# A change to a kernel

A Trainium2 kernel in raw Bass. Each change is traced through the code before it is run; then its result is given, and at the end why.

## The inputs

From the reference program:

~~~python
kernel_name = 'mk_adaln_ffn_d2_seqx_r8_b6c822'
~~~

The reference program's inputs, by name, type and shape:

~~~text
x: float32 [8, 256, 128]
cond_64: float32 [8, 64]
mask_BxS_bf1: bool [8, 256]
L0_cond_g_norm: float32 [128]
L0_cond_Wq: float32 [128, 1024]
L0_cond_Wkv: float32 [128, 128]
L0_cond_q_scale: float32 [64]
L0_cond_k_scale: float32 [64]
L0_cond_null_attn_bias: float32 [16]
L0_cond_w0: float32 [1, 128]
L0_cond_b0: float32 [128]
L0_cond_g0: float32 [128]
L0_cond_w1: float32 [128, 128]
L0_cond_b1: float32 [128]
L0_cond_g1: float32 [128]
L0_cond_w2: float32 [128, 16]
L0_cond_b2: float32 [16]
L0_cond_Wout: float32 [1024, 128]
L0_cond_g_out: float32 [128]
L0_ffn_Wr: float32 [128, 8]
L0_ffn_rb: float32 [8]
L0_ffn_W1: float32 [8, 128, 256]
L0_ffn_W2: float32 [8, 256, 128]
L0_ffn_W3: float32 [8, 128, 256]
L0_ffn_Ws1: float32 [128, 256]
L0_ffn_Ws2: float32 [256, 128]
L0_ffn_Ws3: float32 [128, 256]
L1_cond_wt: float32 [8, 128]
L1_cond_wg: float32 [8, 64]
L1_cond_w_gate: float32 [8, 128, 64]
L1_cond_w_up: float32 [8, 128, 64]
L1_cond_w_down: float32 [8, 64, 128]
L1_cond_sw_gate: float32 [128, 128]
L1_cond_sw_up: float32 [128, 128]
L1_cond_sw_down: float32 [128, 128]
L1_ffn_attn_mask: bool [512, 512]
L1_ffn_Wg: float32 [128, 16]
L1_ffn_Wq: float32 [16, 128, 64]
L1_ffn_bq: float32 [16, 64]
L1_ffn_Wkv: float32 [16, 128, 128]
L1_ffn_bkv: float32 [16, 128]
L1_ffn_Wo: float32 [16, 64, 128]
L1_ffn_bo: float32 [128]
L1_ffn_ln_g: float32 [128]
L1_ffn_ln_b: float32 [128]
~~~

## The kernel

This version passes the check below. Parts that the changes do not touch are left out, as marked.

~~~python
from contextlib import ExitStack
import concourse.bass as bass
from concourse import mybir
F32 = mybir.dt.float32
F32R = mybir.dt.float32r
BF16 = mybir.dt.bfloat16
U8 = mybir.dt.uint8
ALU = mybir.AluOpType
ACT = mybir.ActivationFunctionType
AX = mybir.AxisListType.X
P = 128
B, S, D = 8, 256, 128
T = S // P
HEADS, DH = 16, 64
PAIRS = HEADS // 2
GROUPS = HEADS // 4
E = 8
HID = 256
HC = HID // P
# ... lines 20 to 26 left out
SPLIT = [("wq", HEADS * DH), ("wkv", 2 * DH), ("wr", E), ("wt", E), ("w3", X0 * HID), ("w1", X0 * HID),
         ("mg", X1 * P), ("mu", X1 * P)]
NSPLIT = sum(n for _, n in SPLIT)
HEAD = 2 * E + HEADS * DH + 2 * DH
# ... lines 31 to 33 left out
DOWN = [("w2", X0 * HC * D), ("wout", PAIRS * D), ("wd", X1 * D)]
NDOWN = sum(n for _, n in DOWN)
ROWS = [("w0", D), ("b0", D), ("g0", D), ("b1", D), ("g1", D), ("nk", P), ("nv", P), ("cond", B * DH)]
NROWS = sum(n for _, n in ROWS)
KROWS = [("null_bias", HEADS), ("rb", E), ("ln_g", D), ("ln_b", D), ("nv_row", DH)]
NKROWS = sum(n for _, n in KROWS)
COLS = ["g_norm", "q_scale", "k_scale", "g_out", "b2", "pos0", "pos1"]
MATS = [("w1m", D), ("w2m", HEADS), ("wg", E), ("ident", P)]
NMATS = sum(n for _, n in MATS)
KT = S + 2
# ... lines 44 to 52 stand in the diff
LEAD = 3
D_ALL = ["YT", "LOG0"] + [f"D{e}" for e in range(X0)] + ["X1T", "LOG1", "WT", "WB0", "WB1", "DOWN"]
ND = len(D_ALL)
NGU = X0 + 3
# ... lines 57 to 60 left out
def offsets(parts):
    at, out = 0, {}
    for name, n in parts:
        out[name] = (at, n)
        at += n
    return out
def parts(b):
    return {"att": 0 <= b < B, "pre": b < B - 1, "moe": 1 <= b <= B, "tail": b >= 2}
FULL = {"att": True, "pre": True, "moe": True, "tail": True}
def piece_at(b, h):
    return PIECE_SLOTS.index((b, h)) if isinstance(b, int) and (b, h) in PIECE_SLOTS else None
def m_order(has):
    return [name for name, part in M_ALL if has[part]]
def m_first(b):
    if isinstance(b, int):
        return sum(len(m_order(parts(i))) for i in range(-1, b))
    return b * len(M_ALL) + sum(len(m_order(parts(i))) for i in (-1, 0)) - len(M_ALL)
def m_use(name, b, has):
    return m_first(b) + m_order(has).index(name)
# ... lines 80 to 86 stand in the diff
    eng.wait_ge(sem, value)
class Steps:
    def __init__(self, eng, sem, per):
        self.eng, self.sem, self.per = eng, sem, per
    def start(self, b):
        self.b, self.k = b, 0
    def link(self, ins):
        self.k += 1
        ins.then_inc(self.sem, 1)
        self.eng.wait_ge(self.sem, self.b * self.per + self.k)
    def end(self):
        assert self.k == self.per, (self.k, self.per)
def build(nc, x_in, mask_in, split_in, down_in, rows_in, krows_in, cols_in, mats_in, sel_dram, rel_dram, out):
    with ExitStack() as ctx:
        def sb(name, shape, dt=F32):
            return ctx.enter_context(nc.sbuf_tensor(name, shape, dt))
        def sem(name):
            return ctx.enter_context(nc.semaphore(name))
# ... lines 105 to 107 left out
        bank_pt = bank("bank_pt")
        bank_pv = bank("bank_pv")
        bank_m = bank("bank_m")
# ... lines 111 to 114 left out
        x_sb = sb("x_sb", [P, B * T, D])
        bias_all = sb("bias_all", [P, HEADS, S + 1])
        bias_b = sb("bias_b", [P, HEADS, SW])
        mask_u8 = sb("mask_u8", [P, B, S], U8)
        mask_row, idle = sb("mask_row", [P, SW]), sb("idle", [P, HEADS + 2])
        x_stat, x_mv = sb("x_stat", [P, B * T, 6]), sb("x_mv", [P, B * T, 2])
        x_var, x_rstd = sb("x_var", [P, B * T]), sb("x_rstd", [P, B * T])
        minus_half = sb("minus_half", [P, NSUM])
        kscale = sb("kscale", [P, 1])
        cond_logit = sb("cond_logit", [P, B * E])
# ... lines 125 to 127 left out
        q_raw = sb("q_raw", [P, T, HEADS * DH])
        kv_raw = sb("kv_raw", [P, T, 2 * DH])
        sq = sb("sq", [P, 2, 512])
        ss, rn = sb("ss", [P, NSUM]), sb("rn", [P, NSUM])
        qn = sb("qn", [P, T, HEADS, 2 * DH])
        kn = sb("kn", [P, T, P])
        val = sb("val", [P, T, DH])
        kT_hi, kT_lo = sb("kT_hi", [P, SW], F32R), sb("kT_lo", [P, SW], F32R)
# ... lines 136 to 144 stand in the diff
        y_var, y_rstd = sb("y_var", [P, T]), sb("y_rstd", [P, T])
        yT_hi, yT_lo = sb("yT_hi", [P, S], F32R), sb("yT_lo", [P, S], F32R)
        act_g = sb("act_g", [P, 512])
        hid = sb("hid", [P, X1 * S])
# ... lines 149 to 154 left out
        wT_lo = sb("wT_lo", [E, S], F32R)
        o_stat, o_mv = sb("o_stat", [P, T, 6]), sb("o_mv", [P, T, 2])
        o_var, o_rstd = sb("o_var", [P, T]), sb("o_rstd", [P, T])
        norm, resid = sb("norm", [P, T, D]), sb("resid", [P, T, D])
# ... lines 159 to 165 stand in the diff
        rel = prob[0:HEADS, 3, 0:REL]
        nv_rep, nk_sq, nk_scale = yn[:, 0, :], acc[:, 0, :], acc[:, 1, 0:1]
        so, do, ro, ko, mo = offsets(SPLIT), offsets(DOWN), offsets(ROWS), offsets(KROWS), offsets(MATS)
        def piece(c):
            return HEAD + c * PIECE, min(HEAD + (c + 1) * PIECE, NSPLIT)
        def hi(name, a=0, n=None):
            at, size = so[name]
            return w_hi[:, at + a:at + a + (size if n is None else n)]
        def lo(name, a=0, n=None):
            at, size = so[name]
            return w_lo[:, at + a:at + a + (size if n is None else n)]
# ... lines 177 to 186 left out
        ident = mat("ident")
        sel_in = probT[0:E].rearrange("p a s -> p (a s)")[:, 0:E // 2 * P]
        def mask_bias(engine, h):
            engine.tensor_tensor(bias_b[:, h, SB1:SB1 + S + 1], bias_all[:, h, :], mask_row[:, SB1:SB1 + S + 1], ALU.add)
            return engine.tensor_tensor(bias_b[:, h, SB0:SB0 + P + 1], bias_all[:, h, P:S + 1],
                                        mask_row[:, SB0:SB0 + P + 1], ALU.add)
        ld_small, ld_mats, ld_krows, ld_x0, ld_x = (sem(n) for n in ("ld_small", "ld_mats", "ld_krows", "ld_x0", "ld_x"))
        ld_mask, ld_down, ld_head = sem("ld_mask"), sem("ld_down"), sem("ld_head")
        ld_sel, ld_null = sem("ld_sel"), sem("ld_null")
        ld_piece = [sem(f"ld_piece{c}") for c in range(PIECES)]
        rel_stored, out_stored = sem("rel_stored"), sem("out_stored")
        bias_loaded = [sem(f"bias_loaded{g}") for g in range(GROUPS)]
        hi_split, lo_split = sem("hi_split"), sem("lo_split")
        head_hi, head_lo, sel_ready = sem("head_hi"), sem("head_lo"), sem("sel_ready")
        net_pe, net_act, net_dve, rel_ready = sem("net_pe"), sem("net_act"), sem("net_dve"), sem("rel_ready")
        set_pe, set_dve = sem("set_pe"), sem("set_dve")
        steps_norm, steps_route, steps_last = (sem(n) for n in ("steps_norm", "steps_route", "steps_last"))
        set_var, set_root = sem("set_var"), sem("set_root")
        sums_guarded, sums_rooted = sem("sums_guarded"), sem("sums_rooted")
        y_guarded, y_rooted, o_guarded, o_rooted = (sem(n) for n in ("y_guarded", "y_rooted", "o_guarded", "o_rooted"))
        sum_ready = sem("sum_ready")
        m_full, m_free, m_hi = sem("m_full"), sem("m_free"), sem("m_hi")
        d_full, d_free, d_hi = sem("d_full"), sem("d_free"), sem("d_hi")
        xn_ready, sq_ready, ss_ready = sem("xn_ready"), sem("sq_ready"), sem("ss_ready")
# ... lines 211 to 218 stand in the diff
        w_hi_ready = sem("w_hi_ready")
        diff_ready, tanh_ready, w_ready = sem("diff_ready"), sem("tanh_ready"), sem("w_ready")
        resid_ready, norm_ready = sem("resid_ready"), sem("norm_ready")
        gain_ready, out_ready = sem("gain_ready"), sem("out_ready")
# ... lines 223 to 229 left out
        def _(sp):
# ... lines 231 to 241 left out
            sp.dma_start(x_sb[:, T:B * T, :], x_v[:, T:B * T, :]).then_inc(ld_x, 16)
# ... lines 243 to 245 left out
            for g in range(GROUPS):
                band = bass.AP(rel_dram.tensor, 4 * g * REL, [[1, P], [REL, 4], [1, S]])
# ... lines 248 to 258 left out
            for m in range(B):
                store(m)
            sp.wait_ge(out_stored, 16 * B)
        @block.tensor
        def _(pe):
            def split3(dst, a_hi, a_lo, b_hi, b_lo):
                nc.tensor.matmul(dst, a_hi, b_hi, start=True, stop=False)
                nc.tensor.matmul(dst, a_lo, b_hi, start=False, stop=False)
                return nc.tensor.matmul(dst, a_hi, b_lo, start=False, stop=True)
            def take_m(name, b, has):
                wait(pe, m_free, m_use(name, b, has))
            def q_transposes(p, bq, b, has):
                take_m(f"QP{p}", b, has)
                pe.wait_ge(qn_ready, bq * GROUPS + p // 2 + 1)
                for j in range(2):
                    for t in range(T):
                        mm = nc.tensor.transpose(bank_m[:, (j * T + t) * P:(j * T + t + 1) * P], qn[:, t, 2 * p + j, :],
                                                 ident)
                mm.then_inc(m_full, 1)
            def scores(h, bq, use=None):
                if use is not None:
                    pe.wait_ge(m_free, use + 1)
                wait(pe, s_read, bq * HEADS + h - 1)
                q = qT[:, h // 2 % 2, h % 2, :]
                for t, (at, w) in enumerate(((SB0, P + 2), (SB1, S + 2))):
                    dst = bank_s[h % 2][:, at:at + w]
                    nc.tensor.matmul(dst, q[:, t * P:(t + 1) * P], kT_hi[:, at:at + w], start=True, stop=False)
                    mm = nc.tensor.matmul(dst, q[:, t * P:(t + 1) * P], kT_lo[:, at:at + w], start=False, stop=True)
                mm.then_inc(s_full, 1)
            def p_transposes(h, b):
                n = b * HEADS + h
                pe.wait_ge(p_ready, n + 1)
                wait(pe, pt_copied, n)
                p = prob[:, h % 4, :]
# ... lines 293 to 321 stand in the diff
                                              start=(j == 0), stop=(j == PAIRS - 1))
                mm.then_inc(m_full, 1)
            def x_transposes(b, has):
                take_m("XT", b, has)
                pe.wait_ge(xn_ready, b + 2)
                for t in range(T):
                    mm = nc.tensor.transpose(bank_m[:, t * P:(t + 1) * P], xn[:, t, :], ident)
                mm.then_inc(m_full, 1)
            def q_round(r, b, has):
                take_m(f"Q{r}", b, has)
                t, c = r // 2, r % 2 * 512
                split3(bank_m[:], xnT_hi[:, t * P:(t + 1) * P], xnT_lo[:, t * P:(t + 1) * P],
                       hi("wq", c, 512), lo("wq", c, 512)).then_inc(m_full, 1)
            def kv_round(b, has):
                take_m("KV", b, has)
                for t in range(T):
                    mm = split3(bank_m[:, t * P:(t + 1) * P], xnT_hi[:, t * P:(t + 1) * P],
                                xnT_lo[:, t * P:(t + 1) * P], hi("wkv"), lo("wkv"))
                mm.then_inc(m_full, 1)
            def k_transposes(b, has):
                take_m("KT", b, has)
                pe.wait_ge(kn_ready, b + 2)
                for t in range(T):
                    mm = nc.tensor.transpose(bank_m[:, t * P:(t + 1) * P], kn[:, t, :], ident)
                mm.then_inc(m_full, 1)
            def take_d(name, m):
                wait(pe, d_free, d_use(name, m))
            def tok_transposes(name, src, ready, m):
# ... lines 350 to 352 left out
                for t in range(T):
                    mm = nc.tensor.transpose(bank_d[:, t * P:(t + 1) * P], src[:, t, :], ident)
                mm.then_inc(d_full, 1)
            def logits(name, weight, m):
                take_d(name, m)
                for t in range(T):
                    mm = split3(bank_d[:, t * E:(t + 1) * E], yT_hi[:, t * P:(t + 1) * P],
                                yT_lo[:, t * P:(t + 1) * P], hi(weight), lo(weight))
                mm.then_inc(d_full, 1)
            def gate_up(k, m):
# ... lines 363 to 367 left out
                for side, (dst, read, full) in enumerate(((bank_g, g_read, g_full), (bank_u, u_read, u_full))):
                    wait(pe, read, m * NGU + k)
                    for c, (names, at) in enumerate(parts):
                        mm = split3(dst[:, c * S:(c + 1) * S], hi(names[side], at, P), lo(names[side], at, P),
                                    yT_hi[:], yT_lo[:])
                    mm.then_inc(full, 1)
            def expert_down(e, m):
                take_d(f"D{e}", m)
                pe.wait_ge(u_read, m * NGU + e + 1)
                for t in range(T):
                    for c in range(HC):
                        h0 = (e % 2) * 512 + c * S + t * P
                        mm = nc.tensor.matmul(bank_d[:, t * D:(t + 1) * D], hid[:, h0:h0 + P], dn("w2", e * HC + c),
                                              start=(c == 0), stop=(c == HC - 1))
                mm.then_inc(d_full, 1)
            def weight_transposes(m):
                take_d("WT", m)
                pe.wait_ge(w_ready, 2 * m + 2)
                for t in range(T):
                    mm = nc.tensor.transpose(bank_d[0:E, t * P:(t + 1) * P], w_tok[:, t, :], ident)
                mm.then_inc(d_full, 1)
            def weight_rows(r, m):
                take_d(f"WB{r}", m)
                for j in range(2):
                    dst, pair = bank_d[:, j * S:(j + 1) * S], sel[:, (2 * r + j) * P:(2 * r + j + 1) * P]
                    nc.tensor.matmul(dst, pair, wT_hi[:], start=True, stop=False)
                    mm = nc.tensor.matmul(dst, pair, wT_lo[:], start=False, stop=True)
                mm.then_inc(d_full, 1)
            def layer1_down(m):
                take_d("DOWN", m)
                for t in range(T):
                    for j in range(X1):
                        mm = nc.tensor.matmul(bank_d[:, t * D:(t + 1) * D], hid[:, j * S + t * P:j * S + (t + 1) * P],
                                              dn("wd", j), start=(j == 0), stop=(j == X1 - 1))
                mm.then_inc(d_full, 1)
            def turn(b, has):
                att, pre, moe, tail = (has[n] for n in ("att", "pre", "moe", "tail"))
                m, m1 = b - 1, b - 2
                for h in range(HEADS):
                    if att and h == 0:
                        q_transposes(2, b, b, has)
                    ahead = h + LEAD
                    if att and ahead < HEADS:
                        scores(ahead, b, m_use(f"QP{ahead // 2}", b, has) if ahead % 2 == 0 else None)
                    if pre and ahead >= HEADS:
# ... lines 413 to 420 stand in the diff
                    if isinstance(b, int) and b == 1 and h == 6:
                        pe.wait_ge(lo_split, PIECES)
                    if tail:
                        if h == 0:
# ... lines 425 to 429 left out
                    if pre and h == 1:
                        x_transposes(b, has)
                    if tail:
# ... lines 433 to 439 stand in the diff
                        p_transposes(h, b)
                    if moe and h == 6:
                        tok_transposes("YT", yn, yn_ready, m)
                    if att and h in PAIRS_AT:
                        q_transposes(PAIRS_AT[h], b, b, has)
                    if pre and h in FIRST_PAIRS_AT:
                        q_transposes(FIRST_PAIRS_AT[h], b + 1, b, has)
                    if tail:
                        if h in (3, 4):
                            weight_rows(h - 3, m1)
                        if h == 5:
# ... lines 451 to 471 stand in the diff
                    mm = nc.tensor.transpose(bank_pt[:, t * P:(t + 1) * P], hs[:, t, :], ident)
                mm.then_inc(net_pe, 1)
            first = parts(-1)
            pe.wait_ge(ld_mats, 16)
            hidden_transposes(0)
            x_transposes(-1, first)
            pe.wait_ge(net_dve, HT0_COPIED)
            for t in range(2):
                mm = nc.tensor.matmul(bank_pv[:, t * D:(t + 1) * D], hT[:, t * P:(t + 1) * P], mat("w1m"),
                                      start=True, stop=True)
            mm.then_inc(net_pe, 1)
            pe.wait_ge(head_lo, 1)
            for r in range(4):
                q_round(r, -1, first)
            hidden_transposes(1)
            kv_round(-1, first)
            pe.wait_ge(net_dve, HT1_COPIED)
            nc.tensor.matmul(bank_pv[0:HEADS, 0:S], mat("w2m"), hT, start=True, stop=True).then_inc(net_pe, 1)
            pe.wait_ge(ld_null, 16)
            nc.tensor.transpose(bank_s[1][:, 0:P], row("nk"), ident).then_inc(set_pe, 1)
            nc.tensor.transpose(bank_d[:, 0:P], row("nv"), ident).then_inc(set_pe, 1)
            for half, dst in enumerate((bank_u, bank_g)):
                for i in range(4):
                    b0 = (4 * half + i) * DH
                    mm = nc.tensor.transpose(dst[0:DH, i * P:(i + 1) * P], row("cond")[:, b0:b0 + DH], ident)
                mm.then_inc(set_pe, 1)
            q_transposes(0, 0, -1, first)
            k_transposes(-1, first)
            scores(0, 0, m_use("KT", -1, first))
            scores(1, 0)
            q_transposes(1, 0, -1, first)
            scores(2, 0, m_use("QP1", -1, first))
            pe.wait_ge(set_dve, COND_COPIED1)
            for b in range(B):
                mm = nc.tensor.matmul(bank_d[:, b * E:(b + 1) * E], cond_rep[:, b, :], mat("wg")[0:DH, :],
                                      start=True, stop=True)
            mm.then_inc(set_pe, 1)
            pe.wait_ge(ld_down, 16)
            for j in range(PAIRS):
                mm = nc.tensor.matmul(bank_u[:, 0:D], nv_rep, dn("wout", j), start=(j == 0), stop=(j == PAIRS - 1))
            mm.then_inc(set_pe, 1)
            for b in range(B + 2):
# ... lines 514 to 518 left out
        def _(act):
            def split_hi(c):
                act.wait_ge(ld_piece[c], 16)
                a, b = piece(c)
                nc.scalar.activation(w_hi[:, a:b], stage[c % 2][:, 0:b - a], ACT.Copy).then_inc(hi_split, 1)
            def net_tanh(layer):
                act.wait_ge(net_dve, (TANH0_IN, TANH1_IN)[layer])
                nc.scalar.activation(hs, hb, ACT.Tanh, scale=0.5).then_inc(net_act, 1)
# ... lines 527 to 533 stand in the diff
                    i = nc.scalar.activation(dst, src, ACT.Copy, scale=scale)
                return i
            def copy_q(p, bq, b, has):
                wait(act, s_full, bq * HEADS + 2 * p - 2)
                copy_m(f"QP{p}", b, has, qT[:, p % 2, :, :].rearrange("p j (t s) -> p (j t) s", t=T)).then_inc(m_free, 1)
            def q_high(g, b):
                act.wait_ge(qm_ready, (b + 1) * GROUPS + g + 1)
                nc.scalar.activation(qn[:, :, 4 * g:4 * g + 4, 0:DH].bitcast(F32R),
# ... lines 542 to 549 stand in the diff
                if r == 0:
                    wait(act, qn_ready, (b + 1) * GROUPS)
                copy_m(f"Q{r}", b, has, q_raw[:, r // 2, r % 2 * 512:(r % 2 + 1) * 512]).then_inc(m_free, 1)
            def copy_kv(b, has):
                wait(act, val_ready, b + 1)
                copy_m("KV", b, has, kv_raw[:].rearrange("p t n -> p (t n)")).then_inc(m_free, 1)
            def copy_k(b, has):
                wait(act, s_full, (b + 1) * HEADS)
                copy_m("KT", b, has, kT_hi[:, SB1:SB1 + S], kscale[:, 0:1])
                nc.scalar.activation(kT_hi[:, SB0:SB0 + P], bank_m[:, 0:P], ACT.Copy,
                                     scale=kscale[:, 0:1]).then_inc(k_hi, 1)
            def exps(h, b):
                n = b * HEADS + h
                act.wait_ge(s_read, n + 1)
                p = prob[:, h % 4, :]
# ... lines 565 to 576 stand in the diff
                wait(act, g_read, n)
                w = S if k == X0 else 512
                if k < X0:
                    i = nc.scalar.activation(act_g[:, 0:w], bank_g[:, 0:w], ACT.Tanh, scale=0.5)
# ... lines 581 to 583 left out
            def copy_hi(name, scale, m):
                act.wait_ge(d_full, d_use(name, m) + 1)
                nc.scalar.activation(yT_hi[:], bank_d[:, 0:S], ACT.Copy, scale=scale).then_inc(d_hi, 1)
            def route_tanh(i, m):
                act.wait_ge(diff_ready, 2 * m + i + 1)
                nc.scalar.activation(ldiff[:], ldiff[:], ACT.Tanh, scale=1.0 if i == 0 else 0.5).then_inc(tanh_ready, 1)
            def turn(b, has):
                att, pre, moe, tail = (has[n] for n in ("att", "pre", "moe", "tail"))
                m, m1 = b - 1, b - 2
# ... lines 593 to 600 stand in the diff
                        copy_k(b, has)
                    if moe and h == 6:
                        copy_hi("YT", col("g_out"), m)
                    if moe and h == 7:
                        route_tanh(0, m)
                    if tail:
# ... lines 607 to 610 left out
                        if h == 3:
                            act.wait_ge(d_full, d_use("WT", m1) + 1)
                            nc.scalar.activation(wT_hi[:], bank_d[0:E, 0:S], ACT.Copy).then_inc(w_hi_ready, 1)
                        if h in (1, 2, 3):
                            gate_act(X0 + h - 1, m1)
                    if moe and 6 < h < 6 + X0:
                        gate_act(h - 6, m)
                    if att:
                        copy_pt(h, b)
                    if pre and 10 <= h < 10 + GROUPS:
                        q_high(h - 10, b)
                    if att and h in PAIRS_AT:
                        copy_q(PAIRS_AT[h], b, b, has)
                    if pre and h in FIRST_PAIRS_AT:
                        copy_q(FIRST_PAIRS_AT[h], b + 1, b, has)
                    if tail and h == 5:
                        act.wait_ge(d_full, d_use("DOWN", m1) + 1)
                        wait(act, out_stored, 16 * m1)
                        nc.scalar.activation(norm[:].rearrange("p t d -> p (t d)"), bank_d[:, 0:T * D],
                                             ACT.Copy).then_inc(d_free, 1)
                    if pre and h in Q_AT:
                        copy_q_round(Q_AT[h], b, has)
                    if pre and h == 6:
# ... lines 634 to 641 stand in the diff
                    if pre and ahead >= HEADS:
                        exps(ahead - HEADS, b + 1)
                    if piece_at(b, h) is not None:
                        split_hi(piece_at(b, h))
            first = parts(-1)
# ... lines 647 to 649 left out
            nc.scalar.activation(w_hi[:, 0:HEAD], stage_head, ACT.Copy).then_inc(head_hi, 1)
            nc.scalar.activation(sel[:], sel_in, ACT.Copy).then_inc(sel_ready, 1)
            copy_x(-1, first)
            copy_q_round(0, -1, first)
            net_tanh(1)
            for r in range(1, 4):
                copy_q_round(r, -1, first)
            copy_kv(-1, first)
            act.wait_ge(set_dve, KT_ZEROED)
            q_high(0, -1)
            copy_q(0, 0, -1, first)
            copy_k(-1, first)
            copy_q(1, 0, -1, first)
# ... lines 663 to 668 left out
            for b in range(B + 2):
                turn(b, parts(b))
        @block.gpsimd
        def _(pool):
# ... lines 673 to 682 left out
            def batch_mask(h, b, done=1):
                wait(pool, s_read, b * HEADS + h + 1)
# ... lines 685 to 687 left out
            def square(k, b, has):
                name = f"Q{k}" if k < 4 else "KV"
                pool.wait_ge(m_free, m_use(name, b, has) + 1)
                wait(pool, ss_ready, (b + 1) * QROUNDS + k - 1)
                if k < 4:
                    src = q_raw[:, k // 2, k % 2 * 512:(k % 2 + 1) * 512]
                    dst = sq[:, k % 2, :]
                else:
                    src = kv_raw[:, :, 0:DH]
                    dst = sq[:, k % 2, 0:T * DH].rearrange("p (t d) -> p t d", t=T)
                nc.gpsimd.tensor_tensor(dst, src, src, ALU.mult).then_inc(sq_ready, 1)
            def normalise_q(g, b, has):
# ... lines 700 to 704 left out
                nc.gpsimd.tensor_tensor(q, q, inverse[:, :, :, None].broadcast_to([P, T, 4, DH]),
                                        ALU.mult).then_inc(qm_ready, 1)
            def q_low(g, b):
                pool.wait_ge(qh_ready, (b + 1) * GROUPS + g + 1)
                heads = qn[:, :, 4 * g:4 * g + 4, :]
                nc.gpsimd.tensor_tensor(heads[:, :, :, DH:2 * DH],
                                        q_raw[:, :, 4 * g * DH:4 * (g + 1) * DH].rearrange("p t (h d) -> p t h d", d=DH),
                                        heads[:, :, :, 0:DH], ALU.subtract).then_inc(qn_ready, 1)
            def turn(b, has):
                for h in range(HEADS):
# ... lines 715 to 730 left out
                    if has["tail"] and h == 1:
                        pool.wait_ge(d_free, d_use("X1T", b - 2))
                        wait(pool, out_ready, b - 2)
                        nc.gpsimd.tensor_tensor(resid[:], acc[:], krow("ln_b")[:, None, :].broadcast_to([P, T, D]),
                                                ALU.add).then_inc(resid_ready, 1)
                    if has["tail"] and h == 15:
                        pool.wait_ge(norm_ready, b - 1)
                        nc.gpsimd.tensor_tensor(norm[:], norm[:], krow("ln_g")[:, None, :].broadcast_to([P, T, D]),
                                                ALU.mult).then_inc(gain_ready, 1)
# ... lines 740 to 744 left out
            first = parts(-1)
# ... lines 746 to 754 left out
            for k in range(QROUNDS):
                square(k, -1, first)
# ... lines 757 to 759 left out
            normalise_q(0, -1, first)
            q_low(0, -1)
            pool.wait_ge(set_var, X_VAR)
            inverse_root(x_rstd[:, T:B * T], x_var[:, T:B * T]).then_inc(set_root, 1)
            pool.wait_ge(head_lo, 1)
            for h in range(HEADS // 2):
# ... lines 766 to 770 left out
                if h in (0, 2, 4):
                    normalise_q(h // 2 + 1, -1, first)
                if h in (1, 3, 5):
                    q_low(h // 2 + 1, -1)
            for b in range(B + 2):
                turn(b, parts(b))
        @block.vector
        def _(dve):
            V = nc.vector
            chain = Steps(dve, sem("steps_set"), 0)
# ... lines 781 to 784 left out
            def carry_wait(at):
                V.memset(idle[:, at:at + 1], 0.0)
            def score_min(h, b):
                n = b * HEADS + h
                dve.wait_ge(s_full, n + 1)
                dve.wait_ge(batch_bias, n + 1)
                wait(dve, pt_full, n - 3)
                carry_wait(h)
                for t, (at, w) in enumerate(((SB0, P + 1), (SB1, S + 1))):
                    i = V.tensor_tensor_reduce(out=prob[:, h % 4, at:at + w], in0=bank_s[h % 2][:, at:at + w],
# ... lines 795 to 807 stand in the diff
                V.tensor_tensor(yn[:], bank_m[:, 0:T * D].rearrange("p (t d) -> p t d", t=T),
                                null_out[:, None, :].broadcast_to([P, T, D]), ALU.add).then_inc(m_free, 1)
            def output_stats(b, has):
                norm_steps.start(b - 1)
                dve.wait_ge(m_free, m_use("WO", b, has) + 1)
# ... lines 813 to 821 left out
            def output_scale(b):
                dve.wait_ge(y_rooted, b)
                for t in range(T):
                    i = V.tensor_scalar(yn[:, t, :], yn[:, t, :], y_mv[:, t, 0:1], y_rstd[:, t:t + 1],
                                        ALU.subtract, ALU.mult)
                i.then_inc(yn_ready, 1)
            def take_mask(b):
                wait(dve, batch_bias, (b + 1) * HEADS)
                V.tensor_scalar(mask_row[:, SB1:SB1 + S], mask_u8[:, b + 1, :], -BIG, BIG, ALU.mult, ALU.add)
                V.tensor_scalar(mask_row[:, SB0:SB0 + P], mask_u8[:, b + 1, 0:P], -BIG, BIG, ALU.mult,
                                ALU.add).then_inc(mask_ready, 1)
            def normalise_x(b):
                for t in range(T):
                    n = (b + 1) * T + t
                    i = V.tensor_scalar(xn[:, t, :], x_sb[:, n, :], x_mv[:, n, 0:1], x_rstd[:, bass.ds(n, 1)],
                                        ALU.subtract, ALU.mult)
                i.then_inc(xn_ready, 1)
            def x_low(b):
                dve.wait_ge(m_hi, b + 2)
                V.scalar_tensor_tensor(out=xnT_lo[:], in0=bank_m[:, 0:S], scalar=col("g_norm"),
                                       in1=xnT_hi[:].bitcast(F32), op0=ALU.mult, op1=ALU.subtract).then_inc(m_free, 1)
            def sum_squares(k, b):
                dve.wait_ge(sq_ready, (b + 1) * QROUNDS + k + 1)
                if k < 4:
                    dst, n = ss[:, k * E:(k + 1) * E], 512
                else:
                    dst, n = ss[:, T * HEADS:T * HEADS + T], T * DH
                V.tensor_reduce(dst, sq[:, k % 2, 0:n].rearrange("p (h d) -> p h d", d=DH), AX,
# ... lines 850 to 853 left out
            def normalise_k(b):
                dve.wait_ge(sums_rooted, b + 2)
                for t in range(T):
                    i = V.tensor_scalar(kn[:, t, :].rearrange("p (c d) -> p c d", c=2),
                                        kv_raw[:, t, None, 0:DH].broadcast_to([P, 2, DH]),
                                        rn[:, T * HEADS + t:T * HEADS + t + 1], None, ALU.mult)
                i.then_inc(kn_ready, 1)
            def key_low(at, keys, scale=kscale):
                cs = slice(at, at + keys.free_size())
                return V.scalar_tensor_tensor(out=kT_lo[0:DH, cs], in0=keys, scalar=scale[0:DH, 0:1],
                                              in1=kT_hi[0:DH, cs].bitcast(F32), op0=ALU.mult, op1=ALU.subtract)
            def k_low(b):
                dve.wait_ge(k_hi, b + 2)
# ... lines 867 to 873 stand in the diff
                dve.wait_ge(d_hi, 2 * m + i + 1)
                V.scalar_tensor_tensor(out=yT_lo[:], in0=bank_d[:, 0:S], scalar=scale, in1=yT_hi[:].bitcast(F32),
                                       op0=ALU.mult, op1=ALU.subtract).then_inc(d_free, 1)
            def route_begin(i, m):
# ... lines 878 to 881 left out
                src = bank_d[:, 0:T * E].rearrange("p (t e) -> p t e", t=T)
                if i == 0:
                    V.tensor_scalar(lg[:], src, SCALE_R0, None, ALU.mult).then_inc(d_free, 1)
                    dve.wait_ge(d_free, use + 1)
                    route_steps.link(V.tensor_tensor(cand[:, :, 0:E], lg[:], krow("rb")[:, None, :].broadcast_to(each),
                                                     ALU.add))
                else:
                    V.tensor_tensor(lg[:], src, cond_logit[:, bass.ds(m * E, E)][:, None, :].broadcast_to(each),
                                    ALU.add).then_inc(d_free, 1)
                    dve.wait_ge(d_free, use + 1)
                    route_steps.link(V.tensor_scalar(cand[:, :, 0:E], lg[:], 1.0, None, ALU.mult))
                carry_wait(HEADS)
                for t in range(T):
                    first = V.max(out=top8[:, t, :], in_=cand[:, t, 0:E])
                route_steps.link(first)
                route_steps.link(V.memset(top8[:, :, 2:E], -BIG))
            def route_end(i):
# ... lines 899 to 905 left out
                route_steps.link(V.tensor_tensor(ldiff[:], chosen[:], lg[:], ALU.mult))
                route_steps.link(V.tensor_reduce(lsum[:], ldiff[:], AX, ALU.add))
                V.scalar_tensor_tensor(out=ldiff[:], in0=lsum[:, :, None].broadcast_to(each), scalar=-0.5, in1=lg[:],
                                       op0=ALU.mult, op1=ALU.add).then_inc(diff_ready, 1)
            def route_weights(i, m):
# ... lines 911 to 914 left out
                V.tensor_scalar(w_tok[:], w_tok[:], 0.25 if i == 0 else 0.5, None, ALU.mult).then_inc(w_ready, 1)
                route_steps.end()
            def gate_up(k, m):
# ... lines 918 to 922 left out
                at = k % 2 * 512 if k < X0 else {X0: 4 * S, X0 + 1: 0, X0 + 2: 512}[k]
# ... lines 924 to 933 left out
                V.tensor_tensor(h, h, bank_u[:, 0:w], ALU.mult).then_inc(u_read, 1)
            def add_expert(e, m):
                use = d_use(f"D{e}", m)
                dve.wait_ge(d_full, use + 1)
                wait(dve, d_free, use)
                if e == 0:
                    dve.wait_ge(w_ready, 2 * m + 1)
                    wait(dve, resid_ready, m)
                for t in range(T):
                    before = x_sb[:, m * T + t, :] if e == 0 else acc[:, t, :]
                    scale = w_tok[:, t, e:e + 1] if e < E else 0.5
                    i = V.scalar_tensor_tensor(out=acc[:, t, :], in0=bank_d[:, t * D:(t + 1) * D], scalar=scale,
                                               in1=before, op0=ALU.mult, op1=ALU.add)
# ... lines 947 to 950 left out
            def weight_hidden(r, m):
# ... lines 952 to 954 left out
                V.tensor_tensor(h, h, bank_d[:], ALU.mult).then_inc(d_free, 1)
# ... lines 956 to 967 left out
            def last_scale(m):
                dve.wait_ge(o_rooted, m + 1)
                for t in range(T):
                    i = V.tensor_scalar(norm[:, t, :], norm[:, t, :], o_mv[:, t, 0:1], o_rstd[:, t:t + 1],
                                        ALU.subtract, ALU.mult)
                i.then_inc(norm_ready, 1)
            def turn(b, has):
                att, pre, moe, tail = (has[n] for n in ("att", "pre", "moe", "tail"))
                m, m1 = b - 1, b - 2
                for h in range(HEADS):
                    if pre and h == 0:
# ... lines 979 to 986 stand in the diff
                        token_low("YT", 0, col("g_out"), m)
                    if pre and h == 12:
                        k_low(b)
# ... lines 990 to 993 left out
                            weights_low(m1)
                        if h in (1, 2, 3):
                            gate_up(X0 + h - 1, m1)
# ... lines 997 to 1010 stand in the diff
                            route_end(1)
                        if h == 2:
                            route_weights(1, m1)
                        if h in (3, 4):
                            weight_hidden(h - 3, m1)
                    if moe:
# ... lines 1017 to 1024 left out
                    if pre:
# ... lines 1026 to 1034 left out
                    if moe and h == 6:
# ... lines 1036 to 1043 left out
            def bias_layer(layer, early, *meanwhile):
# ... lines 1045 to 1067 left out
                V.tensor_tensor(hb, hb, row(f"g{layer}")[:, None, :].broadcast_to(both), ALU.mult).then_inc(net_dve, 1)
# ... lines 1069 to 1071 left out
                V.tensor_scalar(hs, hs, 0.5, None, ALU.mult).then_inc(net_dve, 1)
                meanwhile[1]()
                dve.wait_ge(net_pe, (HT0, HT1)[layer])
                V.tensor_copy(hT, bank_pt[:, 0:2 * P]).then_inc(net_dve, 1)
# ... lines 1076 to 1107 left out
            V.tensor_scalar(rel[:, 0:S], bank_pv[0:HEADS, 0:S], col("b2", HEADS), -1.0, ALU.add,
                            ALU.mult).then_inc(rel_ready, 1)
            V.memset(mask_row[:, S:S + 2], 0.0)
            V.memset(mask_row[:, SB0 + P:SW], 0.0)
# ... lines 1112 to 1115 left out
            V.tensor_scalar(bias_all[:, :, S], krow("null_bias"), -1.0, None, ALU.mult)
# ... lines 1117 to 1120 left out
            chain.link(V.tensor_tensor(nk_scale, kscale[:], rn[:, NSUM - 1:NSUM], ALU.mult))
            dve.wait_ge(set_pe, NK_T)
            for at in (S, SB0 + P):
                chain.link(V.tensor_scalar(kT_hi[:, at:at + 1], bank_s[1][:, 0:1], nk_scale, None, ALU.mult))
                low = key_low(at, bank_s[1][0:DH, 0:1], nk_scale)
            low.then_inc(set_dve, 1)
            dve.wait_ge(ld_x, 16)
            x_stats(T, B * T, end=False)
# ... lines 1129 to 1131 left out
            for half, src in enumerate((bank_u, bank_g)):
                dve.wait_ge(set_pe, COND_T0 + half)
                V.tensor_copy(cond_rep[:, 4 * half:4 * half + 4, :],
                              src[0:DH, :].rearrange("p (b n) -> p b n", b=4)).then_inc(set_dve, 1)
# ... lines 1136 to 1142 left out
                for h in then:
                    score_min(h, 0)
            dve.wait_ge(set_pe, COND)
            V.tensor_copy(cond_logit[:], bank_d[:, 0:B * E]).then_inc(set_dve, 1)
# ... lines 1147 to 1152 stand in the diff
    import numpy as np
    import concourse.bacc as bacc
    from concourse.bass_utils import run_bass_kernel_spmd
    i = {name: np.asarray(a) for name, a in inputs.items()}
    assert i["x"].shape == (B, S, D) and i["x"].shape[0] // i["L1_ffn_Wq"].shape[0] == 0
# ... lines 1158 to 1187 left out
    out = nc.dram_tensor("out", (B, S, D), F32, kind="ExternalOutput").ap()
# ... lines 1189 to 1191 left out
~~~

## The check

Each version is built for the chip and then run in the instruction-level simulator with its race detector on. The run must end, and the outputs must be finite and agree with the reference within bounds. A version can fail by a data race, a semaphore race, a deadlock, NaN or inf, wrong values, a read of memory that it has not written, or a refusal by the build. The simulator fills memory that was never written with NaN and refuses most reads of bytes that still belong to an earlier tile.

## Change 1, to the kernel above

~~~diff
--- before.py
+++ after.py
@@ -44,9 +44,9 @@
 SB1, SB0 = 0, KT
 SW = KT + P + 2
 REL = S + P
-M_ALL = [("QP2", "att"), ("QP3", "att"), ("XT", "pre"), ("Q0", "pre"), ("OT3", "moe"), ("Q1", "pre"), ("WO", "moe"),
-         ("Q2", "pre"), ("QP4", "att"), ("QP5", "att"), ("Q3", "pre"), ("KV", "pre"), ("OT0", "att"), ("QP6", "att"),
-         ("QP7", "att"), ("OT1", "att"), ("QP0", "pre"), ("KT", "pre"), ("QP1", "pre"), ("OT2", "att")]
+M_ALL = [("QP2", "att"), ("QP3", "att"), ("XT", "pre"), ("Q0", "pre"), ("WO", "moe"), ("Q1", "pre"), ("Q2", "pre"),
+         ("QP4", "att"), ("QP5", "att"), ("Q3", "pre"), ("KV", "pre"), ("QP6", "att"), ("QP7", "att"), ("QP0", "pre"),
+         ("KT", "pre"), ("QP1", "pre")]
 Q_AT = {1: 0, 2: 1, 3: 2, 5: 3}
 PAIRS_AT = {0: 3, 4: 4, 5: 5, 8: 6, 9: 7}
 FIRST_PAIRS_AT = {11: 0, 13: 1}
@@ -80,7 +80,7 @@
 def d_use(name, m):
     return m * ND + D_ALL.index(name)
 def each_reversed(ap):
-    return bass.AP(ap.tensor, ap.offset + P - 1, [list(ap.ap[0]), [P, 4], [-1, P]])
+    return bass.AP(ap.tensor, ap.offset + P - 1, [list(ap.ap[0]), [P, ap.free_size() // P], [-1, P]])
 def wait(eng, sem, value):
     if isinstance(value, int) and value <= 0:
         return
@@ -136,9 +136,8 @@
         qT = sb("qT", [P, 2, 2, S], F32R)
         prob = sb("prob", [P, 4, SW])
         s_min, s_sum = sb("s_min", [P, 4, T]), sb("s_sum", [P, T, HEADS])
-        probT = sb("probT", [P, 2, 3 * P])
-        r_sum = sb("r_sum", [P, T, 4])
-        on = sb("on", [P, 2, T, 4 * DH])
+        probT = sb("probT", [P, 4, 3 * P])
+        r_sum = sb("r_sum", [P, 4, T])
         oT = sb("oT", [P, PAIRS, S])
         yn = sb("yn", [P, T, D])
         y_stat, y_mv = sb("y_stat", [P, T, 6]), sb("y_mv", [P, T, 2])
@@ -159,7 +158,7 @@
         rows = oT[:].rearrange("p a s -> p (a s)")[:, 0:NROWS]
         later = bias_b[:].rearrange("p h w -> p (h w)")
         stage_head = later[:, 0:HEAD]
-        cond_rep = on[0:DH].rearrange("p a t d -> p (a t d)").rearrange("p (b n) -> p b n", b=B)
+        cond_rep = probT[0:DH].rearrange("p a s -> p (a s)")[:, 4 * P:4 * P + B * P].rearrange("p (b n) -> p b n", b=B)
         stage = [hid[:, 0:PIECE], hid[:, PIECE:2 * PIECE]]
         hb, hs = (act_g[:, i * 2 * D:(i + 1) * 2 * D].rearrange("p (t d) -> p t d", t=2) for i in range(2))
         hT = acc[:].rearrange("p t d -> p (t d)")
@@ -211,8 +210,8 @@
         qm_ready, qh_ready, qn_ready = sem("qm_ready"), sem("qh_ready"), sem("qn_ready")
         kn_ready, val_ready, k_hi = sem("kn_ready"), sem("val_ready"), sem("k_hi")
         batch_bias, mask_ready, half_bias = sem("batch_bias"), sem("mask_ready"), sem("half_bias")
-        s_full, s_read, p_ready = sem("s_full"), sem("s_read"), sem("p_ready")
-        pt_full, pt_copied, pv_done, on_ready = sem("pt_full"), sem("pt_copied"), sem("pv_done"), sem("on_ready")
+        s_full, s_read, e_ready, p_ready = sem("s_full"), sem("s_read"), sem("e_ready"), sem("p_ready")
+        pt_full, pt_copied, pv_done, o_copied = sem("pt_full"), sem("pt_copied"), sem("pv_done"), sem("o_copied")
         yn_ready = sem("yn_ready")
         g_full, act_ready, g_read = sem("g_full"), sem("act_ready"), sem("g_read")
         u_full, u_read = sem("u_full"), sem("u_read")
@@ -293,29 +292,23 @@
                 nc.tensor.transpose(bank_pt[:, 0:P], p[:, SB0:SB0 + P], ident)
                 nc.tensor.transpose(bank_pt[:, P:2 * P], p[:, SB1:SB1 + P], ident)
                 nc.tensor.transpose(bank_pt[:, 2 * P:3 * P], p[:, SB1 + P:SB1 + 2 * P], ident).then_inc(pt_full, 1)
-            def values(h, b):
-                n = b * HEADS + h
-                pe.wait_ge(pt_copied, n + 1)
-                if h == 0:
+            def values(g, b):
+                n = b * PAIRS + g
+                pe.wait_ge(pt_copied, 2 * n + 2)
+                if g == 0:
                     pe.wait_ge(val_ready, b + 1)
-                if h % 4 == 0:
-                    wait(pe, on_ready, b * GROUPS + h // 4)
-                pt, o = probT[:, h % 2, :], (h % 4) * DH
-                out0 = bank_pv[:, o:o + DH]
-                out1 = bank_pv[:, 4 * DH + o:4 * DH + o + DH]
-                nc.tensor.matmul(out0, pt[:, 0:P], val[:, 0, :], start=True, stop=True)
-                nc.tensor.matmul(out1, pt[:, P:2 * P], val[:, 0, :], start=True, stop=False)
-                nc.tensor.matmul(out1, pt[:, 2 * P:3 * P], val[:, 1, :], start=False, stop=True).then_inc(pv_done, 1)
-            def o_transposes(g, bo, b, has):
-                take_m(f"OT{g}", b, has)
-                pe.wait_ge(on_ready, bo * GROUPS + g + 1)
-                for j in range(2):
-                    for t in range(T):
-                        mm = nc.tensor.transpose(bank_m[:, (j * T + t) * P:(j * T + t + 1) * P],
-                                                 on[:, g % 2, t, j * P:(j + 1) * P], ident)
-                mm.then_inc(m_full, 1)
+                wait(pe, o_copied, n - 1)
+                at = g % 2 * S
+                first, second = (probT[:, (2 * g + j) % 4, :] for j in range(2))
+                low, high = bank_pv[0:DH, at:at + S], bank_pv[DH:P, at:at + S]
+                nc.tensor.matmul(low, val[:, 0, :], first[:, 0:S], start=True, stop=False)
+                nc.tensor.matmul(high, val[:, 0, :], second[:, 0:S], start=True, stop=False)
+                nc.tensor.matmul(low[:, P:S], val[:, 1, :], first[:, S:S + P], start=False, stop=True)
+                nc.tensor.matmul(high[:, P:S], val[:, 1, :], second[:, S:S + P], start=False,
+                                 stop=True).then_inc(pv_done, 1)
             def out_projection(b, has):
                 take_m("WO", b, has)
+                pe.wait_ge(o_copied, b * PAIRS)
                 for t in range(T):
                     for j in range(PAIRS):
                         mm = nc.tensor.matmul(bank_m[:, t * D:(t + 1) * D], oT[:, j, t * P:(t + 1) * P], dn("wout", j),
@@ -413,8 +406,6 @@
                         n = ahead - HEADS
                         scores(n, b + 1, m_use(("KT", "QP1")[n // 2], b, has) if n % 2 == 0 else None)
                     if moe and h == 2:
-                        o_transposes(3, m, b, has)
-                    if moe and h == 3:
                         out_projection(b, has)
                     if pre and h == 12:
                         k_transposes(b, has)
@@ -433,7 +424,7 @@
                         if h in (1, 2, 3):
                             gate_up(X0 + h - 1, m1)
                     if moe and h == 0:
-                        values(HEADS - 1, m)
+                        values(PAIRS - 1, m)
                     if moe and 6 < h < 6 + X0:
                         gate_up(h - 6, m)
                     if att:
@@ -451,21 +442,17 @@
                             layer1_down(m1)
                     if moe and 7 <= h < 7 + X0:
                         expert_down(h - 7, m)
-                    if att and h == 1:
-                        values(h - 1, b)
                     if pre and h in Q_AT:
                         q_round(Q_AT[h], b, has)
                     if pre and h == 6:
                         kv_round(b, has)
                     if att and h == 6:
-                        values(h - 1, b)
+                        values(h // 2 - 1, b)
                     if moe and h == 6:
                         logits("LOG0", "wr", m)
                         gate_up(0, m)
-                    if att and h >= 1 and h not in (1, 6):
-                        values(h - 1, b)
-                    if att and h in (6, 10, 14):
-                        o_transposes((h - 6) // 4, b, b, has)
+                    if att and h >= 2 and h % 2 == 0 and h != 6:
+                        values(h // 2 - 1, b)
             def hidden_transposes(layer):
                 pe.wait_ge(net_dve, (HS0, HS1)[layer])
                 for t in range(2):
@@ -527,7 +514,7 @@
             def copy_m(name, b, has, dst, scale=None):
                 u = m_use(name, b, has)
                 wait(act, m_full, u + 1)
-                src = each_reversed(bank_m[:]) if name[0:2] in ("QP", "OT") else bank_m[:, 0:dst.free_size()]
+                src = each_reversed(bank_m[:]) if name[0:2] == "QP" else bank_m[:, 0:dst.free_size()]
                 if scale is None:
                     i = nc.scalar.activation(dst, src, ACT.Copy)
                 else:
@@ -542,8 +529,12 @@
                                      q_raw[:, :, 4 * g * DH:4 * (g + 1) * DH].rearrange("p t (h d) -> p t h d", d=DH),
                                      ACT.Copy).then_inc(qh_ready, 1)
             def copy_o(g, b, has):
-                copy_m(f"OT{g}", b, has,
-                       oT[:, 2 * g:2 * g + 2, :].rearrange("p j (t s) -> p (j t) s", t=T)).then_inc(m_free, 1)
+                act.wait_ge(pv_done, b * PAIRS + g + 1)
+                if g == 0 and has["moe"]:
+                    act.wait_ge(m_full, m_use("WO", b, has) + 1)
+                nc.scalar.activation(oT[:, g, :].rearrange("p (t s) -> p t s", t=T),
+                                     each_reversed(bank_pv[:, g % 2 * S:(g % 2 + 1) * S]),
+                                     ACT.Copy).then_inc(o_copied, 1)
             def copy_x(b, has):
                 copy_m("XT", b, has, xnT_hi[:], col("g_norm")).then_inc(m_hi, 1)
             def copy_q_round(r, b, has):
@@ -565,12 +556,12 @@
                 for t, (at, w) in enumerate(((SB0, P + 1), (SB1, S + 1))):
                     i = nc.scalar.activation(p[:, at:at + w], p[:, at:at + w], ACT.Exp, scale=-1.0,
                                              bias=s_min[:, h % 4, t:t + 1], accum_out=s_sum[:, t, h:h + 1])
-                i.then_inc(p_ready, 1)
+                i.then_inc(e_ready, 1)
             def copy_pt(h, b):
                 n = b * HEADS + h
                 act.wait_ge(pt_full, n + 1)
-                wait(act, pv_done, n - 1)
-                nc.scalar.activation(probT[:, h % 2, :], bank_pt[:, 0:3 * P], ACT.Copy).then_inc(pt_copied, 1)
+                wait(act, pv_done, n // 2 - 1)
+                nc.scalar.activation(probT[:, h % 4, :], bank_pt[:, 0:3 * P], ACT.Copy).then_inc(pt_copied, 1)
             def gate_act(k, m):
                 n = m * NGU + k
                 act.wait_ge(g_full, n + 1)
@@ -593,8 +584,8 @@
                 for h in range(HEADS):
                     if att and h == 0:
                         copy_q(2, b, b, has)
-                    if moe and h == 2:
-                        copy_o(3, b, has)
+                    if moe and h == 1:
+                        copy_o(PAIRS - 1, m, has)
                     if pre and h == 1:
                         copy_x(b, has)
                     if pre and h == 12:
@@ -634,8 +625,8 @@
                         copy_kv(b, has)
                     if moe and h == 6:
                         gate_act(0, m)
-                    if att and h in (6, 10, 14):
-                        copy_o((h - 6) // 4, b, has)
+                    if att and h >= 3 and h % 2 == 1:
+                        copy_o(h // 2 - 1, b, has)
                     ahead = h + LEAD
                     if att and ahead < HEADS:
                         exps(ahead, b)
@@ -795,13 +786,15 @@
                                                in1=bias_b[:, h, at:at + w], scale=1.0, scalar=3e38, op0=ALU.add,
                                                op1=ALU.min, accum_out=s_min[:, h % 4, t:t + 1])
                 i.then_inc(s_read, 1)
-            def normalise_values(g, b):
-                dve.wait_ge(pv_done, b * HEADS + 4 * g + 4)
-                V.reciprocal(r_sum[:], s_sum[:, :, 4 * g:4 * g + 4]).then_inc(sum_ready, 1)
-                dve.wait_ge(sum_ready, b * GROUPS + g + 1)
-                V.tensor_tensor(on[:, g % 2].rearrange("p t (h d) -> p t h d", h=4),
-                                bank_pv[:].rearrange("p (t h d) -> p t h d", t=T, h=4),
-                                r_sum[:, :, :, None].broadcast_to([P, T, 4, DH]), ALU.mult).then_inc(on_ready, 1)
+            def invert_sums(h, b):
+                dve.wait_ge(e_ready, b * HEADS + h + 1)
+                V.reciprocal(r_sum[:, h % 4, :], s_sum[:, :, h]).then_inc(sum_ready, 1)
+            def normalise(h, b):
+                dve.wait_ge(sum_ready, b * HEADS + h + 1)
+                for t, (at, w) in enumerate(((SB0, P), (SB1, S))):
+                    i = V.tensor_scalar(prob[:, h % 4, at:at + w], prob[:, h % 4, at:at + w],
+                                        r_sum[:, h % 4, t:t + 1], None, ALU.mult)
+                i.then_inc(p_ready, 1)
             def take_output(b, has):
                 use = m_use("WO", b, has)
                 dve.wait_ge(m_full, use + 1)
@@ -867,7 +860,7 @@
                 key_low(SB1, bank_m[0:DH, 0:S])
                 key_low(SB0, bank_m[0:DH, 0:P]).then_inc(m_free, 1)
             def shift_values(b):
-                wait(dve, pv_done, b * HEADS)
+                wait(dve, pv_done, b * PAIRS)
                 V.tensor_tensor(val[:], kv_raw[:, :, DH:2 * DH], krow("nv_row")[:, None, :].broadcast_to([P, T, DH]),
                                 ALU.subtract).then_inc(val_ready, 1)
             def token_low(name, i, scale, m):
@@ -979,8 +972,6 @@
                         normalise_x(b)
                     if pre and h == 1:
                         x_low(b)
-                    if att and h in (5, 9, 13):
-                        normalise_values((h - 5) // 4, b)
                     if moe and h == 3:
                         take_output(b, has)
                     if moe and h == 6:
@@ -997,14 +988,20 @@
                     if moe and 6 < h < 6 + X0:
                         gate_up(h - 6, m)
                     ahead = h + LEAD
+                    if att and ahead - 1 < HEADS:
+                        invert_sums(ahead - 1, b)
+                    if pre and ahead - 1 >= HEADS:
+                        invert_sums(ahead - 1 - HEADS, b + 1)
                     if att and ahead < HEADS:
                         score_min(ahead, b)
                     if pre and ahead >= HEADS:
                         score_min(ahead - HEADS, b + 1)
+                    if att and ahead - 1 < HEADS:
+                        normalise(ahead - 1, b)
+                    if pre and ahead - 1 >= HEADS:
+                        normalise(ahead - 1 - HEADS, b + 1)
                     if att and h == 0:
                         shift_values(b)
-                    if moe and h == 0:
-                        normalise_values(3, m)
                     if tail:
                         if h == 1:
                             route_begin(1, m1)
@@ -1147,6 +1144,9 @@
             x_stats(T, B * T, begin=False)
             dve.wait_ge(set_pe, NULL_OUT)
             V.tensor_copy(null_out[:], bank_u[:, 0:D]).then_inc(set_dve, 1)
+            for h in (0, 1):
+                invert_sums(h, 0)
+                normalise(h, 0)
             for b in range(B + 2):
                 turn(b, parts(b))
 def kernel(**inputs):
~~~

### Trace

1. Hunks in order.
 - M_ALL: OT0..OT3 removed, WO moved between Q0 and Q1.
 - each_reversed: block count taken from the AP.
 - Buffers: probT 2→4 slots, r_sum [P,4,T], `on` gone.
 - cond_rep moved into probT.
 - Semaphores: e_ready and o_copied new, on_ready gone.
 - values: per pair, transposed output in bank_pv; o_transposes gone; out_projection waits o_copied.
 - PE turn: new values calls.
 - ACT: copy_m, copy_o, exps, copy_pt and turn.
 - DVE: normalise_values replaced by invert_sums and normalise; shift_values wait; turn; prologue for heads 0 and 1.

2. bank_m order. PE issues QP2, QP3 (h=0), XT, Q0 (h=1), WO, Q1 (h=2), Q2 (h=3), QP4 (4), QP5, Q3 (5), KV (6), QP6 (8), QP7 (9), QP0 (11), KT (12), QP1 (13). That is the new M_ALL exactly, so `take_m` indices agree. WO is freed by `take_output` at DVE h=3.

3. Aliases. probT has 4*384 = 1536 columns. sel_in takes 0:512 and cond_rep 512:1536, an exact fit. cond_rep is written by DVE and read by PE after COND_COPIED1. Slot 1 is first overwritten by `copy_pt(1,0)`, which waits pt_full 2, behind the PE cond matmuls; the Trainium skill states that matmuls complete in program order. sel_in is read by ACT before any exps, and every copy_pt waits pt_full, which follows e_ready through DVE's p_ready and PE's transposes. Space: probT gains 3072 bytes per partition, `on` frees 4096.

4. Arithmetic of values. Both tiles' queries against keys 0:P go to columns 0:256, then keys P:2P add to columns 128:256. Does the second `start=True` destroy the first head's bits? Low is on partitions 0–63, high on 64–127. The zero region is bank × written quadrants, so each clear stays in its own half. The later `start=False` finds its bits set and adds. The other column half belongs to a finished group, whose data stays. Layout in oT is head-in-pair × d on partitions, as the old transposes gave, and the reversal uses 256/128 = 2 blocks. Values are right.

5. Normalisation. exps gives e_ready n+1; invert_sums waits it, and normalise waits sum_ready n+1, covering the same-engine read of r_sum. normalise then gives p_ready, which p_transposes waits. The sum includes the null column; only keys are scaled, and the null part arrives through null_out. Heads: prologue 0 and 1, then h=0 does 2, h=13 does 15, h=14 and 15 do the next batch's 0 and 1. None is missed or doubled. score_min(n) waits pt_full n-3, so prob, s_min and r_sum slots are free before reuse.

6. probT reuse. copy_pt(n) overwrites head n-4, in pair n//2-2, and waits pv_done n//2-1. For n=6 it waits 2, so pairs 0 and 1 are done. That closes. At n=16 it waits 7 (pair 6, issued at h=14); at n=18 it waits 8, issued at h=0 of the next turn.

7. Cycles? DVE turn h waits e_ready of head h+2, given at ACT turn h-1. That turn needs p_transposes(h-1), whose p_ready came at DVE turn h-3. score_min(h+3) needs transposes through h-1. shift_values(b) needs 8b pv_done, the last from PE h=0, which needs only copy_pt(15,b-1) and earlier score reads. No cycle in the printed lines.

8. oT. out_projection waits o_copied 8b, met by copy_o(7,m) at ACT h=1. copy_o(0,b) overwrites oT[:,0] after `m_full` for WO. Later pairs follow it on ACT. For b=0 the overwritten `rows` were read by prologue instructions ahead of the p_ready and pv_done chain on DVE and PE.

9. bank_pv. Removed here: `wait(pe, on_ready, b * GROUPS + h // 4)`, which held PE off the bank until DVE had read the whole of it. Now `wait(pe, o_copied, n - 1)` with `at = g % 2 * S`. Can values(g) write while copy_o(g-1) reads?
 - Take b=0, g=3, n=3. The wait asks o_copied ≥ 2, which is copy_o(0) and copy_o(1). copy_o(2) is not covered.
 - copy_o(2) reads bank_pv[:, 0:256] on all 128 partitions; values(3) writes columns 256:512 on the same four quadrants. Bytes are disjoint, but bank and quadrants are the same. [P,512] fp32 is one 2 KiB bank.

10. Does another wait order them? values(3) waits pt_copied 8, from copy_pt(7) at ACT h=7. copy_o(2) is also at ACT h=7, but later in the turn: `copy_pt(h, b)` comes first. PE at h=8 waits s_read 10 for scores(11) (score_min(9), DVE h=6), p_ready 9 (normalise(8), DVE h=6, from exps(8) at ACT h=5), pt_copied 8, and for QP6 the release of KV (ACT h=6) and qn_ready 4 (q_low(3,-1), before the turns). None follows copy_o(2). After copy_pt(7) completes, ACT goes to copy_o(2) while PE runs three transposes, q_transposes and values(3).

11. Other trips. g=0 is closed for b≥1: out_projection at h=2 waits o_copied 8b first. g=1 at h=4 waits o_copied 0, which `wait` skips for b=0, and copy_o(0) follows copy_pt(3) in ACT h=3. QP4's take_m waits Q2's copy, also ahead of copy_o(0) in that turn. values(7) in the next turn waits o_copied 6, with copy_o(6) at ACT h=15 after copy_pt(15). So the gap recurs in every batch.

12. The rule. The Trainium skill's PSUM page says a TensorE write and a ScalarE read of one bank × quadrant at once collide even at disjoint columns, and that semaphores must guard by bank rather than by address. Two column halves of one bank on the same quadrants are therefore no double buffer between two engines.

13. Weighing. Data flow, bit handling, M order, aliases and slot reuse all close, and no hang appears. What remains is values(g) against copy_o(g-1) in bank_pv, unordered from pair 1 of the first batch on. The forecast is a data race of the PSUM bank kind. The remaining doubt is whether the detector judges by bank or only by bytes, and whether the two accesses meet in time.

Verdict before the run: it fails with a data race (chance of passing: 22 in 100).

### Result

The version failed with a data race.

~~~text
PsumBankConflict: PSUM bank conflict (core 0): PE WRITE(bank_pv) and the earlier Activation READ(bank_pv) both use PSUM bank 3, partitions 0-31, and nothing orders them: the earlier instruction is Activation instruction #41 and engine PE is only synchronized with Activation instructions through #40.
Prior Instruction I-4831 : ACT Activation wait:S[pv_done]>=1 out=[dt.float32@oT_set:[[2048, 128], [1, 256]]] in=[dt.float32@bank_pv_set+127:[[512, 128], [128, 2], [-1, 128]], 0, 1, 0] func=ActivationFunctionType.Copy  update:S[o_copied]++1
Current Instruction I-298 :  PE Matmult wait:S[pt_copied]>=4 out=[dt.float32@bank_pv_set+256:[[512, 64], [1, 256]]] in=[dt.float32@probT_set+768:[[1536, 128], [1, 256]], dt.float32@val_set:[[128, 128], [1, 64]]] start_tensor_calc=True stop_tensor_calc=False tile_size=(128, 64) tile_position=(0, 0) 
~~~

## Trying a fix

Steps 9 and 11 found it: the message shows pair 1, pt_copied >= 4 and column 256, against copy_o(0), pv_done >= 1. There `wait(pe, o_copied, n - 1)` asks 0 and is skipped. Asking n guards the whole bank against ACT's last read.

~~~diff
--- before.py
+++ after.py
@@ -298,5 +298,5 @@
                 if g == 0:
                     pe.wait_ge(val_ready, b + 1)
-                wait(pe, o_copied, n - 1)
+                wait(pe, o_copied, n)
                 at = g % 2 * S
                 first, second = (probT[:, (2 * g + j) % 4, :] for j in range(2))
~~~

Every values(g) now follows copy_o of the pair before it. That copy stands in ACT turn 2g+1 and needs only values(g-1) from PE turn 2g, while values(g) stands in PE turn 2g+2, so no cycle appears; across batches copy_o(7) is already awaited by out_projection. No buffer or count changes. The remaining risk is a fault in left-out lines, such as a wait upset by the new place of WO. Chance of passing: 86 in 100.

The patched version passed the check.

The run confirms that waiting for n orders `values` behind the last read of `bank_pv`; the patched version was not run on a chip. It cures the fault and gives up the overlap of `values(g)` with `copy_o(g-1)`; `g % 2 * S` stays but buys none. The forecast's "needs only values(g-1)" is false for `copy_o(0)` with `has["moe"]`, which also waits for WO in `m_full`. `values(0)` of batch 0 has no pair before it.

## Why change 1 failed

The deciding rule is that engines are kept apart in PSUM by bank × quadrant and not by bytes, as the message and the Trainium skill's PSUM page say. Before the change, `wait(pe, on_ready, b * GROUPS + h // 4)` guarded the bank.

A chip would be harmed when the two accesses meet in time: the page gives `PSUM_COLLISION` and mostly wrong data for the colliding reader.

The trace in hindsight. The forecast of a data race was right. Step 9 decided it by comparing bank and quadrants rather than bytes. Step 11 named the pair that the run reported, and step 12 the rule. The slot counts of step 6, the M order of step 2 and the ACT and PE turns of step 10 hold when recounted. Step 7 is false where it says that PE h=0 "needs only" `copy_pt(15,b-1)` and earlier score reads: `values(7)` of batch b-1 also waits for `o_copied` 8b-2, which `copy_o(5)` gives at ACT h=13, and `q_transposes(2)` waits for `m_free` and `qn_ready`. With the patch the `o_copied` wait asks 8b-1, from `copy_o(6)` at ACT h=15.

The result settles the doubt whether the detector judges by bank: it does, and missing order is enough for a report. That the gap recurs in every batch is not shown by the run, and for batches with a tail it passes over left-out PE lines at h = 0. The pass of the patched version, which keeps the bits, aliases, `oT` and `probT` reuse, agrees in the simulator with what steps 3 to 6 and 8 conclude, and with step 7's finding that there is no cycle.

To carry over. When a change splits one PSUM bank into two column halves on the same quadrants as a double buffer between TensorE and a reading engine, compute the semaphore value for the first trips and check that each write is ordered, by its own wait or by another, after every earlier read of the bank in those quadrants, not only after reads of its own half.
